# A change to a kernel

A Trainium2 kernel in Tile for eight cores. Each change is traced through the code before it is run; then its result is given, and at the end why.

## The inputs

From the reference program:

~~~python
kernel_name = 'mk_adj_preln_d1_adj_r2_c4dc38'
_drawn_inputs = setup_float32
def setup_float32(seed: int=0):
    np.random.seed(seed)
    _w = jnp.asarray
    def _rec_inputs():
        import jax
        import jax.numpy as jnp
        _gk = jax.random.key(0)
        x = 7.22e-05 + 1 * jax.random.normal(jax.random.fold_in(_gk, 1), (64, 128, 128), jnp.float32)
        _w = (1.0 + jnp.arange(128, dtype=jnp.float32)) ** (-0.5)
        _w = _w / _w.mean()
        _pij = jnp.clip(0.0625 * _w[:, None] * _w[None, :], 0.0, 1.0)
        _a = jax.random.uniform(jax.random.fold_in(_gk, 2), (64, 128, 128)) < _pij
        _af = _a.astype(jnp.float32)
        adj = _af
        _nm = jnp.ones((64, 128), dtype=bool)
        nodemask = jnp.where(_nm, 1.0, 0.0).astype(jnp.float32)
        return (x, adj, nodemask)
    x, adj, nodemask = _rec_inputs()
    def _L0_gnn_setup():
        import jax, jax.numpy as jnp
        import numpy as np
        B, N, D, C, L = (64, 256, 128, 128, 5)
        EDGE_P = 0.02
        def _gru_cell(m, h, w_ih, w_hh, b_ih, b_hh):
            gi = m @ w_ih.T + b_ih
            gh = h @ w_hh.T + b_hh
            i_r, i_z, i_n = jnp.split(gi, 3, axis=-1)
            h_r, h_z, h_n = jnp.split(gh, 3, axis=-1)
            r = jax.nn.sigmoid(i_r + h_r)
            z = jax.nn.sigmoid(i_z + h_z)
            n = jnp.tanh(i_n + r * h_n)
            return (1.0 - z) * n + z * h
        key = jax.random.key(0)
        ks = jax.random.split(key, 8)
        x = jax.random.normal(ks[0], (B, N, D), dtype=jnp.float32)
        adj = (jax.random.uniform(ks[1], (B, N, N)) < EDGE_P).astype(jnp.float32)
        mask = jnp.ones((B, N), dtype=jnp.float32)
        s = 1.0 / np.sqrt(C).astype(np.float32)
        weight = jax.random.uniform(ks[2], (L, C, C), minval=-s, maxval=s, dtype=jnp.float32)
        w_ih = jax.random.uniform(ks[3], (3 * C, C), minval=-s, maxval=s, dtype=jnp.float32)
        w_hh = jax.random.uniform(ks[4], (3 * C, C), minval=-s, maxval=s, dtype=jnp.float32)
        b_ih = jax.random.uniform(ks[5], (3 * C,), minval=-s, maxval=s, dtype=jnp.float32)
        b_hh = jax.random.uniform(ks[6], (3 * C,), minval=-s, maxval=s, dtype=jnp.float32)
        return dict(x=x, adj=adj, mask=mask, weight=weight, w_ih=w_ih, w_hh=w_hh, b_ih=b_ih, b_hh=b_hh)
    _L0_gnn_all = _L0_gnn_setup()
    _L0_gnn_in = {k: v for k, v in _L0_gnn_all.items() if k in ('weight', 'w_ih', 'w_hh', 'b_ih', 'b_hh')}
    del _L0_gnn_all
    return {'x': x, 'adj': adj, 'nodemask': nodemask, 'L0_gnn_weight': _L0_gnn_in['weight'], 'L0_gnn_w_ih': _L0_gnn_in['w_ih'], 'L0_gnn_w_hh': _L0_gnn_in['w_hh'], 'L0_gnn_b_ih': _L0_gnn_in['b_ih'], 'L0_gnn_b_hh': _L0_gnn_in['b_hh']}
def setup_float32(seed=0):
    import zlib
    import numpy as np
    out = dict(_drawn_inputs(seed))
    spreads = {}
    factors = {}
    for name, (base, spread) in spreads.items():
        noise = np.random.default_rng([zlib.crc32(name.encode()), seed]).standard_normal(out[name].shape)
        drawn = base * np.exp(spread * noise) if base else spread * noise
        out[name] = jnp.asarray(drawn.astype(out[name].dtype))
    for name, factor in factors.items():
        out[name] = (out[name] * factor).astype(out[name].dtype)
    return out
def setup_inputs():
    return {k: jnp.asarray(v).astype(jnp.bfloat16) for k, v in setup_float32(0).items()}
~~~

## The kernel

This version passes the check below.

~~~python
import concourse.tile as tile
from concourse import mybir, masks
from concourse.libnrt import ArmIdentity
from concourse.kernels.custom_comms.operand import get_peer_info
ACT = mybir.ActivationFunctionType
ALU = mybir.AluOpType
BF = mybir.dt.bfloat16
F32 = mybir.dt.float32
ENG = mybir.EngineType
SH = ("core_a", "core_b", "hbm")
def input_shard_spec():
    return {"x": (SH, None, None), "adj": (SH, None, None), "nodemask": (SH, None)}
def chip_pas(arm):
    base = arm.logical - arm.logical % 8
    by_logical = {ArmIdentity(k, n=128).logical: ArmIdentity(k, n=128).pa for k in range(128)}
    return [by_logical[base + r] for r in range(8)]
ORDER = """
bs0:D ve0:P pow0:P dm:PE dm:PE dm:PE dm:PE dm:PE dm:PE dm:PE dm:PE dm:PE dm:PE whT:PE bs1:D ap01:D ap00:D
ve1:P dm:PE dm:PE dm:PE dm:PE dm:PE dm:PE dm:PE tr0:PE pow1:P whC:A ev0:A bs2:D ve2:P a010:D ap11:D ap10:D
wiT:PE dm:PE dm:PE m00:PE ra00:PE bs3:D wiC:A tr1:PE pow2:P ap20:D a011:P mc00:A sm:PE ag00:PE ev1:A ap21:D
ac00:A hn00:PE ve3:P m01:PE smc:A za00:PE tr2:PE gr00:PE mc01:A sr00:A pow3:P ag01:PE gz00:PE ev2:D gi00:PE
ac01:A hn01:PE ap31:D sz00:A ra01:PE m02:PE ap30:D gr01:PE tr3:PE a013:P gi01:PE t00:D mc02:D na00:PE za01:PE
gz01:PE a012:P sr01:A w00:P n00:A ag02:PE ev3:D ac02:A ra02:PE m03:PE hn02:PE t01:D na01:PE sz01:A gi02:PE
gr02:PE mc03:D u00:P ag03:PE v00:D za02:PE gz02:PE n01:A hn03:PE sr02:A h00:D m10:PE ra03:PE ac03:D u01:P
gr03:PE sz02:A mc10:A v01:D za03:PE w01:P gz03:PE ag10:PE h01:P t02:D u02:D na02:PE gi03:PE sr03:A sz03:A
w02:P n02:A ac10:D ra10:PE m11:PE mc11:A t03:D gr10:PE za10:PE w03:P v02:D gz10:PE h02:D hn10:PE ag11:PE
na03:PE gi10:PE sr10:A u03:P sz10:A za11:PE m12:PE ac11:D n03:A t10:D gz11:PE mc12:A sz11:A ra11:PE gr11:PE
v03:D h03:D hn11:PE ag12:PE na10:PE gi11:PE ac12:D m13:PE za12:PE sr11:A gz12:PE u10:P ra12:PE gr12:PE n10:A
hn12:PE mc13:A t11:D v10:D ag13:PE na11:PE w10:P gi12:PE sz12:A h10:D ra13:PE m20:PE w11:P sr12:A za13:PE
n11:A ac13:D gr13:PE mc20:A gz13:PE sr13:A t12:D hn13:PE ag20:PE na12:PE u11:P v11:D gi13:PE ra20:PE h11:D
m21:PE u12:P ac20:D sz13:A gr20:PE t13:D za20:PE n12:A gz20:PE mc21:A w12:P w13:P v12:D u13:D sr20:A ag21:PE
na13:PE hn20:PE h12:D ac21:D sz20:A gi20:PE m22:PE za21:PE n13:A gz21:PE ra21:PE gr21:PE hn21:PE t20:D mc22:A
v13:D sz21:A ag22:PE h13:D ac22:D w20:P sr21:A na20:PE gi21:PE t21:D m23:PE ra22:PE n20:A gr22:PE u20:P
za22:PE mc23:A gz22:PE sr22:A u21:P hn22:PE ag23:PE na21:PE gi22:PE v20:D ra23:PE h20:D m30:PE sz22:A w21:P
ac23:D n21:A u22:P za23:PE t22:D v21:D mc30:A gr23:PE gz23:PE sr23:A sz23:A hn23:PE h21:D ag30:PE na22:PE
gi23:PE w22:P za30:PE m31:PE ac30:D gz30:PE ra30:PE n22:A gr30:PE t23:D v22:D na23:PE mc31:A ag31:PE u23:D
h22:D ac31:D hn30:PE gi30:PE sz30:A ra31:PE m32:PE sr30:A w23:P gr31:PE za31:PE n23:A w30:P t30:D v23:D
gz31:PE hn31:PE mc32:A sr31:A ag32:PE h23:D na30:PE ac32:D gi31:PE sz31:A ra32:PE m33:PE za32:PE u30:P gr32:PE
n30:A mc33:A gz32:PE hn32:PE t31:D ag33:PE v30:D sr32:A sz32:A u31:P na31:PE gi32:PE h30:D ac33:D ra33:PE
m40:PE t32:D gr33:PE za33:PE n31:A v31:D gz33:PE w31:P w32:P u32:P mc40:A na32:PE ag40:PE hn33:PE gi33:PE
h31:D ac40:D m41:PE sr33:A sz33:A za40:PE gz40:PE w33:P n32:A t33:D v32:D mc41:A h32:D ra40:PE sz40:A gr40:PE
sr40:A hn40:PE ag41:PE na33:PE gi40:PE u33:P za41:PE m42:PE n33:A ac41:D ra41:PE t40:D mc42:A y40:P gz41:PE
v33:D hn41:PE gr41:PE sz41:A u40:P ag42:PE na40:PE w40:D sr41:A gi41:PE y41:P za42:PE h33:D m43:PE ac42:D
ra42:PE gr42:PE n40:A mc43:A sr42:A t41:D v40:D gz42:PE px0:PE hn42:PE u41:D h40:D ag43:PE na41:PE ac43:D
gi42:PE sz42:A po0:PE w41:P ra43:PE t42:D gr43:PE n41:A hn43:PE o0:A gi43:PE na42:PE y42:P v41:D sr43:A
za43:PE h41:D px1:PE po1:PE u42:D gz43:PE t43:D na43:PE n42:A v42:D snd0:P w42:P o1:A sz43:A snd1:P px2:PE
h42:D y43:D po2:PE u43:D n43:A w43:P px3a:PE px3b:PE o2:A v43:D h43:D po3b:PE o3b:A po3a:PE o3a:A snd2:P
snd3:P
"""
def kernel(tc, ins, outs):
    nc = tc.nc
    with (
        tc.sbuf_pool(name="const", bufs=1) as cp,
        tc.sbuf_pool(name="work", bufs=4) as wp,
        tc.psum_pool(name="ps", bufs=2) as pp,
    ):
        ident = cp.tile([128, 128], BF, name="ident")
        masks.make_identity(nc, ident[:])
        ev = [cp.tile([128, 7, 256], BF, name=f"ev{g}") for g in range(4)]
        with tc.collective(replica_groups=[list(range(8))], shared_outs=[e[:] for e in ev], sems=4) as cc:
            body(tc, nc, cc, cp, wp, pp, ev, ident, ins, outs[0])
def body(tc, nc, cc, cp, wp, pp, ev, ident, ins, out):
    x, adj, mask = ins["x"], ins["adj"], ins["nodemask"]
    W, wih, whh = ins["L0_gnn_weight"], ins["L0_gnn_w_ih"], ins["L0_gnn_w_hh"]
    bih, bhh = ins["L0_gnn_b_ih"], ins["L0_gnn_b_hh"]
    B, L, NG, GB = 8, 5, 4, 2
    SPLIT = True
    C = GB * 128
    xr = cp.tile([128, NG, GB, 128], BF, name="xr")
    at = cp.tile([128, B, 128], BF, name="at")
    a01 = cp.tile([128, B, 128], BF, name="a01")
    wt = cp.tile([128, L, 128], BF, name="wt")
    wi = cp.tile([128, 3, 128], BF, name="wi")
    wh = cp.tile([128, 3, 128], BF, name="wh")
    wiT = cp.tile([128, 384], BF, name="wiT")
    whT = cp.tile([128, 384], BF, name="whT")
    sm = cp.tile([2, 384], BF, name="sm")
    ones = cp.tile([2, 1], BF, name="ones")
    smT = cp.tile([128, 4], F32, name="smT")
    warm = cp.tile([128, 1], F32, name="warm")
    wz = cp.tile([128, 512], BF, name="wz")
    mkb = cp.tile([128, B * 128], BF, name="mkb")
    stats = cp.tile([128, NG, GB, 6], F32, name="stats")
    mv = cp.tile([128, NG, GB, 2], F32, name="mv")
    rstd = cp.tile([128, NG, GB], F32, name="rstd")
    ve = cp.tile([128, NG, GB], F32, name="ve")
    nmr = cp.tile([128, NG, GB], F32, name="nmr")
    nhalf = cp.tile([128, B], F32, name="nhalf")
    h0 = cp.tile([128, NG, GB, 128], BF, name="h0")
    ot = [cp.tile([128, GB, 128], BF, name=f"ot{g}") for g in range(NG)]
    b_in, b_hn = smT[:, 2:3], smT[:, 3:4]
    xv = x.rearrange("(n b) j c -> n (b j) c", n=NG).rearrange("n (p s) c -> p n s c", s=GB)
    nc.vector.memset(wz[:], 0.0)
    nc.vector.memset(ones[:], 1.0)
    nc.sync.dma_start(out=xr[:, 0], in_=xv[:, 0])
    nc.scalar.dma_start(out=wh[:], in_=whh.rearrange("(p s) c -> p s c", s=3))
    nc.sync.dma_start(out=xr[:, 1:4], in_=xv[:, 1:4])
    nc.scalar.activation(warm[:], wz[:, 0:1], ACT.Sigmoid)
    nc.scalar.dma_start(out=wt[:, 0, :], in_=W[0])
    nc.sync.dma_start(out=sm[0:1, :], in_=bih.rearrange("(o p) -> o p", o=1))
    nc.scalar.dma_start(out=wi[:], in_=wih.rearrange("(p s) c -> p s c", s=3))
    nc.sync.dma_start(out=sm[1:2, :], in_=bhh.rearrange("(o p) -> o p", o=1))
    for b in range(0, B, GB):
        nc.sync.dma_start(out=at[:, b : b + GB, :], in_=adj[b : b + GB].rearrange("b i j -> i b j"))
    nc.sync.dma_start(out=wt[:, 1:3, :], in_=W[1:3].rearrange("l d e -> d l e"))
    nc.sync.dma_start(out=wt[:, 3:5, :], in_=W[3:5].rearrange("l d e -> d l e"))
    nc.sync.dma_start(out=mkb[:], in_=mask[:, :].flatten().partition_broadcast(128))
    V = {"D": nc.vector, "P": nc.gpsimd}
    E = {}
    def acopy(e, dst, src):
        if e == "A":
            nc.scalar.copy(dst, src)
        else:
            nc.vector.tensor_copy(dst, src)
    nc.gpsimd.memset(nhalf[:], -0.5)
    dmb = []
    def e_dm(e):
        if not dmb:
            dmb.append(pp.tile([128, C], F32, name="pw", tag="rz", bufs=2))
        nc.tensor.matmul(dmb[0][:], wz[:, 0:128], wz[:, 0:C], start=True, stop=True)
    E["dm"] = e_dm
    def ma(n, dt):
        return pp.tile([128, n], dt, name="ma", tag="ma", bufs=4)[:]
    def mm(out, lhs, rhs, start, stop):
        nc.tensor.matmul(out, lhs, rhs, start=start, stop=stop)
    def split(v, s):
        return v.rearrange("p (s c) -> p s c", s=s)
    def weights(nm, src, dst):
        box = {}
        def e_t(e):
            box["pt"] = split(ma(384, BF), 3)
            for s in range(3):
                nc.tensor.transpose(box["pt"][:, s, :], src[:, s, :], ident[:])
        def e_c(e):
            acopy(e, dst[:].rearrange("c (p s) -> c p s", s=3), box["pt"].rearrange("c s p -> c p s"))
        E[nm + "T"], E[nm + "C"] = e_t, e_c
    weights("wh", wh, whT)
    weights("wi", wi, wiT)
    bx0 = {}
    def e_sm(e):
        p = bx0["p"] = ma(4, F32)
        mm(p[:, 0:1], sm[:, 0:128], ones[:, 0:1], True, False)
        mm(p[:, 1:2], sm[:, 128:256], ones[:, 0:1], False, False)
        mm(p[:, 2:3], sm[0:1, 256:384], ones[0:1, 0:1], False, False)
        mm(p[:, 3:4], sm[:, 256:384], ident[0:2, 1:2], False, True)
    def e_smc(e):
        acopy(e, smT[:], bx0["p"])
    E["sm"], E["smc"] = e_sm, e_smc
    hs = {}
    def newh(g):
        hs[g] = wp.tile([128, C], BF, name=f"h{g}", tag=f"h{g}", bufs=3)
        return hs[g]
    def startup(g):
        def e_bs(e):
            for s in range(GB):
                nc.vector.bn_stats(stats[:, g, s, :], xr[:, g, s, :])
            for s in range(GB):
                nc.vector.bn_aggr(mv[:, g, s, :], stats[:, g, s, :])
        E[f"bs{g}"] = e_bs
        E[f"ve{g}"] = lambda e: V[e].tensor_scalar(ve[:, g, :], mv[:, g, :, 1], 1e-5, None, op0=ALU.add)
        def e_nm(e):
            if e == "D":
                nc.vector.scalar_tensor_tensor(nmr[:, g, :], mv[:, g, :, 0], -1.0, rstd[:, g, :], op0=ALU.mult, op1=ALU.mult)
            else:
                nc.gpsimd.tensor_scalar(nmr[:, g, :], mv[:, g, :, 0], -1.0, None, op0=ALU.mult)
                nc.gpsimd.tensor_mul(nmr[:, g, :], nmr[:, g, :], rstd[:, g, :])
        E[f"nm{g}"] = e_nm
        E[f"pow{g}"] = lambda e: nc.gpsimd.tensor_tensor(rstd[:, g, :], ve[:, g, :], nhalf[:, 0:GB], op=ALU.pow)
        def e_ap(e, s):
            if e == "A":
                nc.scalar.activation(h0[:, g, s, :], xr[:, g, s, :], ACT.Relu, bias=nmr[:, g, s : s + 1], scale=rstd[:, g, s : s + 1])
            else:
                nc.vector.tensor_scalar(h0[:, g, s, :], xr[:, g, s, :], mv[:, g, s, 0:1], rstd[:, g, s : s + 1],
                                        op0=ALU.subtract, op1=ALU.mult)
        for s in range(GB):
            E[f"ap{g}{s}"] = lambda e, s=s: e_ap(e, s)
        box = {}
        def e_tr(e):
            box["pt"] = split(ma(C, BF), GB)
            for s in range(GB):
                nc.tensor.transpose(box["pt"][:, s, :], h0[:, g, s, :], ident[:])
        def e_ev(e):
            src = box["pt"].rearrange("c s p -> c p s")
            dst = newh(g)[:].rearrange("c (p s) -> c p s", s=GB)
            if e == "A":
                nc.scalar.activation(dst, src, ACT.Relu)
            else:
                nc.vector.tensor_scalar(dst, src, 0.0, None, op0=ALU.max)
        E[f"tr{g}"], E[f"ev{g}"] = e_tr, e_ev
        gs = slice(g * GB, (g + 1) * GB)
        def e_a01(e):
            if e == "D":
                nc.vector.tensor_scalar(a01[:, gs, :], at[:, gs, :], 0.0, None, op0=ALU.not_equal)
            else:
                nc.gpsimd.tensor_scalar(a01[:, gs, :], at[:, gs, :], 0.0, 0.0, op0=ALU.is_equal, op1=ALU.is_equal)
        E[f"a01{g}"] = e_a01
    def layer(l, g):
        bx = {}
        k = f"{l}{g}"
        def T(nm):
            bx[nm] = wp.tile([128, C], BF, name=nm, bufs=6)
            return bx[nm][:]
        def e_m(e):
            bx["h"] = hs[g]
            bx["pm"] = ma(C, F32)
            for b in range(GB):
                nc.tensor.matmul(bx["pm"][:, b * 128 : (b + 1) * 128], bx["h"][:, b * 128 : (b + 1) * 128],
                                 wt[:, l, :], start=True, stop=True)
        def e_ag(e):
            bx["pa"] = ma(C, F32)
            for b in range(GB):
                nc.tensor.matmul(bx["pa"][:, b * 128 : (b + 1) * 128], bx["m"][:, b * 128 : (b + 1) * 128],
                                 a01[:, g * GB + b, :], start=True, stop=True)
        def e_ra(e):
            bx["pr"] = pp.tile([128, C], F32, name="pr", tag="rz", bufs=2)
            mm(bx["pr"][:], whT[:, 0:128], hs[g][:], True, False)
        def e_za(e):
            bx["pz"] = pp.tile([128, C], F32, name="pz", tag="rz", bufs=2)
            mm(bx["pz"][:], whT[:, 128:256], hs[g][:], True, False)
        def e_hn(e):
            bx["hi"] = pp.tile([128, 2, C], F32, name="phi", tag="hi", bufs=2)
            mm(bx["hi"][:, 0, :], whT[:, 256:384], hs[g][:], True, True)
        E["m" + k], E["ag" + k], E["ra" + k], E["za" + k], E["hn" + k] = e_m, e_ag, e_ra, e_za, e_hn
        E["mc" + k] = lambda e: acopy(e, T("m"), bx["pm"])
        E["ac" + k] = lambda e: acopy(e, T("a"), bx["pa"])
        E["gr" + k] = lambda e: mm(bx["pr"][:], wiT[:, 0:128], bx["a"][:], False, True)
        E["gz" + k] = lambda e: mm(bx["pz"][:], wiT[:, 128:256], bx["a"][:], False, True)
        E["gi" + k] = lambda e: mm(bx["hi"][:, 1, :], wiT[:, 256:384], bx["a"][:], True, False)
        E["sr" + k] = lambda e: nc.scalar.activation(T("r"), bx["pr"][:], ACT.Sigmoid, bias=smT[:, 0:1])
        E["sz" + k] = lambda e: nc.scalar.activation(T("z"), bx["pz"][:], ACT.Sigmoid, bias=smT[:, 1:2])
        E["t" + k] = lambda e: nc.vector.scalar_tensor_tensor(
            T("t"), bx["hi"][:, 0, :], b_hn, bx["r"][:], op0=ALU.add, op1=ALU.mult)
        E["na" + k] = lambda e: mm(bx["hi"][:, 1, :], ident[:], bx["t"][:], False, True)
        gm = slice(g * C, (g + 1) * C)
        E["y" + k] = lambda e: V[e].tensor_mul(T("z2"), bx["z"][:], mkb[:, gm])
        if l == L - 1:
            E["u" + k] = lambda e: V[e].tensor_sub(T("u"), mkb[:, gm], bx["z2"][:])
        else:
            E["u" + k] = lambda e: V[e].tensor_scalar(T("u"), bx["z"][:], -1.0, 1.0, op0=ALU.mult, op1=ALU.add)
        E["w" + k] = lambda e: V[e].tensor_mul(T("w"), bx["z2" if l == L - 1 else "z"][:], hs[g][:])
        E["n" + k] = lambda e: nc.scalar.activation(T("n"), bx["hi"][:, 1, :], ACT.Tanh, bias=b_in)
        E["v" + k] = lambda e: V[e].tensor_mul(T("v"), bx["u"][:], bx["n"][:])
        E["h" + k] = lambda e: V[e].tensor_add(newh(g)[:], bx["v"][:], bx["w"][:])
    def own(g):
        return ot[g][:].rearrange("p s c -> p (s c)")
    def dst(g):
        return out.rearrange("(r n b) j c -> n r (b j c)", r=8, n=NG)[g].rearrange("r (p f) -> p r f", p=128)
    seq = [int(w[3]) for w in ORDER.split() if w.startswith("snd")]
    def send(g):
        for arm in tc.SwitchCoreId([ENG.Pool], n=128):
            pas = chip_pas(arm)
            me = arm.logical % 8
            if me != 0:
                peer = get_peer_info(pas[me], pas[0])
                cc.remote_dma(ev[g][:, me - 1, :], own(g), remote_sem=cc.sems[g], pid=peer.peer_pid,
                              routing_id=peer.peer_routing_id, dma_engine_mask=peer.peer_dma_mask)
            elif g == seq[0]:
                cc.wait_entry_barrier(synchronizes=[t[:] for t in ev])
    def receive():
        for arm in tc.SwitchCoreId([ENG.Pool, ENG.SP], n=128):
            pas = chip_pas(arm)
            if arm.logical % 8 != 0:
                continue
            total = sum(get_peer_info(pas[r], pas[0]).peer_dma_mask.bit_count() for r in range(1, 8))
            def mine(g):
                nc.sync.dma_start(out=dst(g)[:, 0, :], in_=own(g))
            mine(seq[0])
            for n, g in enumerate(seq):
                if n + 1 < NG:
                    mine(seq[n + 1])
                cc.wait_inc(cc.sems[g], total, acquire=[ev[g][:]])
                nc.sync.dma_start(out=dst(g)[:, 1:8, :], in_=ev[g][:])
    def finish(g):
        bx = {}
        last = SPLIT and g == NG - 1
        def e_px(e, b):
            if last:
                bx[b] = ma(128, F32)
                mm(bx[b], ident[:], xr[:, g, b], True, False)
            else:
                bx[b] = split(ma(C, F32), GB)
                mm(bx[b], ident[:], xr[:, g], True, False)
        def e_po(e, b):
            hv = hs[g][:].rearrange("c (p s) -> c s p", s=GB)
            if last:
                mm(bx[b], hv[:, b, :], ident[:], False, True)
            else:
                for s in range(GB):
                    mm(bx[b][:, s, :], hv[:, s, :], ident[:], False, s == GB - 1)
        def e_o(e, b):
            acopy(e, ot[g][:, b] if last else ot[g][:], bx[b])
        for b, sb in enumerate(("a", "b") if last else ("",)):
            E[f"px{g}{sb}"] = lambda e, b=b: e_px(e, b)
            E[f"po{g}{sb}"] = lambda e, b=b: e_po(e, b)
            E[f"o{g}{sb}"] = lambda e, b=b: e_o(e, b)
        E[f"snd{g}"] = lambda e: send(g)
    for g in range(NG):
        startup(g)
        finish(g)
        for l in range(L):
            layer(l, g)
    with tc.manual_schedule(engines={ENG.PE, ENG.Activation, ENG.DVE, ENG.Pool}):
        for item in ORDER.split():
            name, e = item.split(":")
            E[name](e)
        receive()
~~~

## The check

Each version is built for the chip and then run in the instruction-level simulator with its race detector on. The run must end, and the outputs must be finite and agree with the reference within bounds. A version can fail by a data race, a semaphore race, a deadlock, NaN or inf, wrong values, a read of memory that it has not written, or a refusal by the build. The simulator fills memory that was never written with NaN and refuses most reads of bytes that still belong to an earlier tile. Tile gives a tile its slot at its first write; tiles of one tag take their slots in the order in which the code first writes them, while other ready work may be reordered; a deadlock over slots is found when the kernel is built.

## Change 1, to the kernel above

~~~diff
--- before.py
+++ after.py
@@ -17,20 +17,20 @@
 ORDER = """
 bs0:D ve0:P pow0:P dm:PE dm:PE dm:PE dm:PE dm:PE dm:PE dm:PE dm:PE dm:PE dm:PE whT:PE bs1:D ap01:D ap00:D
 ve1:P dm:PE dm:PE dm:PE dm:PE dm:PE dm:PE dm:PE tr0:PE pow1:P whC:A ev0:A bs2:D ve2:P a010:D ap11:D ap10:D
-wiT:PE dm:PE dm:PE m00:PE ra00:PE bs3:D wiC:A tr1:PE pow2:P ap20:D a011:P mc00:A sm:PE ag00:PE ev1:A ap21:D
-ac00:A hn00:PE ve3:P m01:PE smc:A za00:PE tr2:PE gr00:PE mc01:A sr00:A pow3:P ag01:PE gz00:PE ev2:D gi00:PE
-ac01:A hn01:PE ap31:D sz00:A ra01:PE m02:PE ap30:D gr01:PE tr3:PE a013:P gi01:PE t00:D mc02:D na00:PE za01:PE
-gz01:PE a012:P sr01:A w00:P n00:A ag02:PE ev3:D ac02:A ra02:PE m03:PE hn02:PE t01:D na01:PE sz01:A gi02:PE
-gr02:PE mc03:D u00:P ag03:PE v00:D za02:PE gz02:PE n01:A hn03:PE sr02:A h00:D m10:PE ra03:PE ac03:D u01:P
-gr03:PE sz02:A mc10:A v01:D za03:PE w01:P gz03:PE ag10:PE h01:P t02:D u02:D na02:PE gi03:PE sr03:A sz03:A
-w02:P n02:A ac10:D ra10:PE m11:PE mc11:A t03:D gr10:PE za10:PE w03:P v02:D gz10:PE h02:D hn10:PE ag11:PE
-na03:PE gi10:PE sr10:A u03:P sz10:A za11:PE m12:PE ac11:D n03:A t10:D gz11:PE mc12:A sz11:A ra11:PE gr11:PE
-v03:D h03:D hn11:PE ag12:PE na10:PE gi11:PE ac12:D m13:PE za12:PE sr11:A gz12:PE u10:P ra12:PE gr12:PE n10:A
-hn12:PE mc13:A t11:D v10:D ag13:PE na11:PE w10:P gi12:PE sz12:A h10:D ra13:PE m20:PE w11:P sr12:A za13:PE
-n11:A ac13:D gr13:PE mc20:A gz13:PE sr13:A t12:D hn13:PE ag20:PE na12:PE u11:P v11:D gi13:PE ra20:PE h11:D
-m21:PE u12:P ac20:D sz13:A gr20:PE t13:D za20:PE n12:A gz20:PE mc21:A w12:P w13:P v12:D u13:D sr20:A ag21:PE
-na13:PE hn20:PE h12:D ac21:D sz20:A gi20:PE m22:PE za21:PE n13:A gz21:PE ra21:PE gr21:PE hn21:PE t20:D mc22:A
-v13:D sz21:A ag22:PE h13:D ac22:D w20:P sr21:A na20:PE gi21:PE t21:D m23:PE ra22:PE n20:A gr22:PE u20:P
+wiT:PE dm:PE dm:PE m00:PE ra00:PE bs3:D wiC:A tr1:PE pow2:P ap20:D a011:P mc00:A sm:PE dm:PE ag00:PE ev1:A
+ap21:D ac00:A hn00:PE ve3:P m01:PE smc:A za00:PE tr2:PE gr00:PE mc01:A sr00:A pow3:P dm:PE ag01:PE gz00:PE
+ev2:D gi00:PE ac01:A hn01:PE ap31:D sz00:A ra01:PE m02:PE ap30:D gr01:PE tr3:PE a013:P gi01:PE t00:D mc02:D
+na00:PE za01:PE gz01:PE a012:P sr01:A w00:P n00:A ag02:PE ev3:D ac02:A ra02:PE m03:PE hn02:PE t01:D na01:PE
+sz01:A gi02:PE gr02:PE mc03:D u00:P ag03:PE v00:D za02:PE gz02:PE n01:A hn03:PE sr02:A h00:D m10:PE ra03:PE
+ac03:D u01:P gr03:PE sz02:A mc10:A v01:D za03:PE w01:P gz03:PE ag10:PE h01:P t02:D u02:D na02:PE gi03:PE
+sr03:A sz03:A w02:P n02:A ac10:D ra10:PE m11:PE mc11:A t03:D gr10:PE za10:PE w03:P v02:D gz10:PE h02:D hn10:PE
+ag11:PE na03:PE gi10:PE sr10:A u03:P sz10:A za11:PE m12:PE ac11:D n03:A t10:D gz11:PE mc12:A sz11:A ra11:PE
+gr11:PE v03:D h03:D hn11:PE ag12:PE na10:PE gi11:PE ac12:D m13:PE za12:PE sr11:A gz12:PE u10:P ra12:PE gr12:PE
+n10:A hn12:PE mc13:A t11:D v10:D ag13:PE na11:PE w10:P gi12:PE sz12:A h10:D ra13:PE m20:PE w11:P sr12:A
+za13:PE n11:A ac13:D gr13:PE mc20:A gz13:PE sr13:A t12:D hn13:PE ag20:PE na12:PE u11:P v11:D gi13:PE ra20:PE
+h11:D m21:PE u12:P ac20:D sz13:A gr20:PE t13:D za20:PE n12:A gz20:PE mc21:A w12:P w13:P v12:D u13:D sr20:A
+ag21:PE na13:PE hn20:PE h12:D ac21:D sz20:A gi20:PE m22:PE za21:PE n13:A gz21:PE ra21:PE gr21:PE hn21:PE t20:D
+mc22:A v13:D sz21:A ag22:PE h13:D ac22:D w20:P sr21:A na20:PE gi21:PE t21:D m23:PE ra22:PE n20:A gr22:PE u20:P
 za22:PE mc23:A gz22:PE sr22:A u21:P hn22:PE ag23:PE na21:PE gi22:PE v20:D ra23:PE h20:D m30:PE sz22:A w21:P
 ac23:D n21:A u22:P za23:PE t22:D v21:D mc30:A gr23:PE gz23:PE sr23:A sz23:A hn23:PE h21:D ag30:PE na22:PE
 gi23:PE w22:P za30:PE m31:PE ac30:D gz30:PE ra30:PE n22:A gr30:PE t23:D v22:D na23:PE mc31:A ag31:PE u23:D
~~~

### Trace

1. The diff, in its order.
 - Hunk, third `ORDER` line: inserts `dm:PE` between `sm:PE` and `ag00:PE`. It touches PE and the PSUM tile `dmb[0]` (name `pw`, tag `rz`, `bufs=2`).
 - Same hunk, fourth line: inserts `dm:PE` between `pow3:P` and `ag01:PE`. Same engine, same tile.
 - Same hunk, remaining lines: re-wrapped down to `mc22:A v13:D sz21:A ...`. No helper, shape, pool, semaphore or DMA changes.

2. Re-wrapping. `ORDER.split()` splits on any whitespace, so line breaks carry nothing. Is an item lost or swapped at a seam? Old line 3 ends `ev1:A ap21:D`, followed by `ac00:A hn00:PE`; the new text has `ev1:A` / `ap21:D ac00:A hn00:PE`. Old `gi00:PE` / `ac01:A hn01:PE` becomes `ev2:D gi00:PE ac01:A hn01:PE`. Old `hn02:PE t01:D na01:PE sz01:A gi02:PE` / `gr02:PE` becomes `na01:PE` / `sz01:A gi02:PE gr02:PE`. Further down, `n10:A` / `hn12:PE` becomes `n10:A hn12:PE`, and `ag21:PE` / `na13:PE hn20:PE` becomes `ag21:PE na13:PE hn20:PE`. The order is preserved; the only change in content is the two insertions.

3. Operands of the new instructions. `e_dm` runs `nc.tensor.matmul(dmb[0][:], wz[:, 0:128], wz[:, 0:C], start=True, stop=True)`. With C = 256 the output is [128, 256] fp32, 1 KiB per partition, within one bank. `wz` is [128, 512] bf16, written by `nc.vector.memset(wz[:], 0.0)` before the schedule. It has one buffer and nothing overwrites it. Legality and written bytes close here. Result values cannot change through the data either: `dmb[0]` is read by nothing.

4. Which tile do the new calls write? `if not dmb: dmb.append(pp.tile(...))` makes the tile once, at the first `dm`. Every later `dm`, the two new ones included, writes that same object. So the insertions do not request new slots; they lengthen the life of the first `rz` tile. In the passing order the last `dm` items are in `wiT:PE dm:PE dm:PE m00:PE ra00:PE`, so the life of `pw` ends before `ra00`. Now its last access is the `dm` just before `ag01`.

5. PSUM capacity. Tag `ma` has 4 buffers, `rz` 2 and `hi` 2. A [128, 2, 256] fp32 `hi` tile is 2 KiB, and each other tile is padded to a bank. 4 + 2 + 2 = 8 banks, the whole of PSUM by the Trainium skill's PSUM page, which gives 8 banks of 2 KiB per partition. There is no spare bank, and `rz` has exactly two slots.

6. The `rz` tag by hand, with first writes in PE order:
 - First `dm`: `pw` takes one slot, call it R0.
 - `ra00`: `bx["pr"] = pp.tile(..., tag="rz", bufs=2)`, then `mm(bx["pr"][:], whT[:, 0:128], hs[g][:], True, False)`. `pr00` takes R1.
 - First added `dm`, before `ag00`: writes `pw` in R0. Both slots are live and nothing new is requested.
 - `za00`: `bx["pz"] = pp.tile(..., tag="rz", bufs=2)` and a first write. This is the third `rz` tile, so it needs R0 or R1 to be free.

7. First insertion alone: does it block? It stands ahead of `za00` on PE. After it, `pw` would have no further access if this were the only insertion, so R0 would be released and `za00` could take it. The first insertion closes as harmless: it adds one matmul before `ag00`, whose operand `bx["m"]` comes from `mc00:A`, unconnected to R0.

8. Second insertion: can R0 be free at `za00`? The PE items from there on in the new order are `ag00`, `hn00`, `m01`, `za00`, `tr2`, `gr00`, `dm`, `ag01`, `gz00`. The access `dm` to `pw` comes after `za00`. A tile's release depends on all its accessors, so R0 is released only after that `dm`. The four engines are in `tc.manual_schedule(engines={ENG.PE, ...})`, where the body emits each item in `ORDER` order, so PE reaches that `dm` only past `za00`. The Trainium skill's TensorE page states that matmuls start and complete in program order and that only LDWEIGHTS is pulled ahead, so hardware reordering does not help. `za00` waits for the release of R0; the release of R0 waits for `dm`; `dm` sits behind `za00`.

9. Can R1 be free instead? `pr00` is accessed by `ra00`, then `gr00` (`mm(bx["pr"][:], wiT[:, 0:128], bx["a"][:], False, True)`), then `sr00`, the Sigmoid reading `bx["pr"][:]` on Activation. `gr00:PE` stands after `za00:PE` in the new line (`za00:PE tr2:PE gr00:PE`). So R1 is released after `sr00`, which needs `gr00`, which is behind `za00` on PE. This is a second closed cycle. Both possible slots depend on PE work that follows the instruction needing the slot.

10. Would the tile be handed over early, making this a stale access rather than a wait? That would require `pw` to be released at the `dm` before `za00`. The later `dm` is traced as an accessor of the same `pw` object, and release is generated from all accessors, so no early release follows from the printed lines. Slots are taken at first write, and `za00` is the first write of `pz`, so the request falls exactly there.

11. Comparison with the passing order: there, R0 is free before `ra00`, `za00` takes R0, and `ra01` takes R1 after `sr00:A`, which stands earlier than `ra01:PE`. The old schedule had exactly enough slots; the second added `dm` removes one across `za00`.

12. Remaining places. Tag `ma` (4 buffers) and `hi` (2 buffers) see no new tile. The remote sends, `cc.sems[g]` and `receive()` are unchanged. `w00`, `n00` and the later layers keep their order. Nothing else fails before `za00`.

13. Weighing. One fault, certain on every schedule because PE order is fixed: `za00` needs a third `rz` slot while `pw` is held for a `dm` queued after it and `pr00` is held for `gr00`, also queued after it. The forecast is a deadlock over slots, found at the build.

Verdict before the run: it deadlocks (chance of passing: 3 in 100).

### Result

The version deadlocked.

~~~text
concourse.bass_interp.DeadlockException: Deadlock detected!
Tile pz_255 (needed by I-256, InstMatmult from kernel.py::125) is waiting for a slot of tag 'rz' of pool 'ps' (bufs=2); all of that tag's slots are held by pr_219, pw_166.
If the tiles on a line above must be live at the same time, raise bufs= for their tag or give some of them another tag.
Core 0, ins I-258, InstMatmult from kernel.py::181 deadlocked waiting for instruction I-256, InstMatmult from kernel.py::125 to start in instruction I-258
Core 0, ins I-259, InstMatmult from kernel.py::181 deadlocked waiting for instruction I-258, InstMatmult from kernel.py::181 to start in instruction I-259
Core 0, ins I-260, InstMatmult from kernel.py::125 deadlocked waiting for instruction I-259, InstMatmult from kernel.py::181 to start in instruction I-260
Core 0, ins I-264, InstActivation from kernel.py::229 deadlocked waiting for instruction I-260, InstMatmult from kernel.py::125 to complete in instruction I-264
Core 0, ins I-266, InstMatmult from kernel.py::120 deadlocked waiting for instruction I-260, InstMatmult from kernel.py::125 to start in instruction I-266
Core 0, ins I-268, InstMatmult from kernel.py::212 deadlocked waiting for instruction I-266, InstMatmult from kernel.py::120 to start in instruction I-268
Core 0, ins I-268, InstMatmult from kernel.py::212 deadlocked waiting for instruction I-258, InstMatmult from kernel.py::181 to start in instruction I-268
Core 0, ins I-269, InstMatmult from kernel.py::212 deadlocked waiting for instruction I-268, InstMatmult from kernel.py::212 to start in instruction I-269
Core 0, ins I-269, InstMatmult from kernel.py::212 deadlocked waiting for instruction I-258, InstMatmult from kernel.py::181 to start in instruction I-269
Core 0, ins I-270, InstMatmult from kernel.py::125 deadlocked waiting for instruction I-256, InstMatmult from kernels/tile
~~~

## Trying a fix

Steps 8 and 9 found this: pz_255 is the tile of `za00`, pw_166 is `dmb[0]`, kept live by the `dm` before `ag01`, and pr_219 is `pr00`, awaiting `gr00`. A fresh `pw` per `dm` keeps both insertions and ends each hold at once.

~~~diff
--- before.py
+++ after.py
@@ -114,9 +114,7 @@
             nc.vector.tensor_copy(dst, src)
     nc.gpsimd.memset(nhalf[:], -0.5)
-    dmb = []
     def e_dm(e):
-        if not dmb:
-            dmb.append(pp.tile([128, C], F32, name="pw", tag="rz", bufs=2))
-        nc.tensor.matmul(dmb[0][:], wz[:, 0:128], wz[:, 0:C], start=True, stop=True)
+        pw = pp.tile([128, C], F32, name="pw", tag="rz", bufs=2)
+        nc.tensor.matmul(pw[:], wz[:, 0:128], wz[:, 0:C], start=True, stop=True)
     E["dm"] = e_dm
     def ma(n, dt):
~~~

Before `ag00`, `dm` uses the slot beside `pr00` and frees it for `za00`. Before `ag01`, `dm` waits for the slot of `pr00`, whose last reader `sr00` stands earlier, then frees it for `ra01`. No later item is needed. PSUM stays at eight banks. The small risk is the handling of many write-only tiles in one tag. Chance of passing: 93 in 100.

The patched version passed the check.

The run confirms that a fresh `pw` for each `dm` cures the slot deadlock; the patched version was not run on a chip. Both insertions stay. Part of what it gives up is that the `dm` before `ag01`, and `ag01` behind it on PE, now wait for `sr00` to release the slot of `pr00`. No run tested either inserted `dm` alone, and no other tile needs mending.

## Why change 1 failed

The deciding rule is Tile's: a tile is released only after all its accessors, and the tiles of one tag share its `bufs` slots; the message confirms who holds them. Before the change the last `dm` stood ahead of `ra00`, so the one shared `pw` was finished with before `pr00` and the tile of `za00` had to be live together.

On a chip. The build stops while the instructions are being ordered, so no program exists and nothing reaches a chip.

The trace in hindsight. The forecast was right. Steps 8 and 9 decided it: both holders depend on PE work queued after `za00`. In step 11, that `sr00:A` stands ahead of `ra01:PE` in the passing order is true, and the conclusion that two slots sufficed holds. Step 8's appeal to matmuls completing in order was not needed, since the build fixes the order. The result settles step 10's doubt: `pw` was not released early. Step 7, the first insertion alone, is not run. The patched version keeps two `rz` slots and both insertions, so the fault lay in the long life of the one shared `pw`, not in the number of `dm` items.

To carry over. When an instruction on a tile made once and reused is added later in a manual schedule, recount that tag's live tiles at every first write the longer life now crosses, and, where no slot is free, check that some holder's remaining accesses can all finish without waiting for that write, by data or by the order of an engine.
